# Ordering of the shared `misc` PSUM bank between the tensor engine's turn of attention outputs and its readers, in the hybrid attention and FP4 feed-forward kernel

A Trainium2 kernel in raw Bass, reviewed for correctness before it was run.

## The reference

~~~python
import numpy as np
import jax
import jax.numpy as jnp
def _softmax(x, axis=-1):
    return jax.nn.softmax(x, axis=axis)
def _gelu(x):
    return jax.nn.gelu(x, approximate=True)
def _silu(x):
    return jax.nn.silu(x)
def _sigmoid(x):
    return jax.nn.sigmoid(x)
def _layernorm(x, axis=-1, eps=1e-05):
    m = jnp.mean(x, axis=axis, keepdims=True)
    v = jnp.var(x, axis=axis, keepdims=True)
    return (x - m) / jnp.sqrt(v + eps)
def _scatter_add(tgt, idx, src, axis=0):
    return tgt.at[idx].add(src)
def _segment_sum(src, seg, n):
    return jax.ops.segment_sum(src, seg, n)
kernel_name = 'mk_hybrid_d1_jaxref_r4_96247f'
def setup_inputs(seed: int=0):
    np.random.seed(seed)
    _w = jnp.asarray
    def _L0_attn_a_setup():
        import jax, jax.numpy as jnp
        import numpy as np
        D_MODEL = 256
        NUM_HEADS = 16
        D_HEAD = D_MODEL // NUM_HEADS
        LN_EPS = 1e-05
        def apply_rope(x):
            L = x.shape[2]
            inv_freq = 1.0 / 10000.0 ** (jnp.arange(0, D_HEAD, 2, dtype=jnp.float32) / D_HEAD)
            freqs = jnp.arange(L, dtype=jnp.float32)[:, None] * inv_freq[None, :]
            sin = jnp.sin(freqs)[None, None]
            cos = jnp.cos(freqs)[None, None]
            x1 = x[..., ::2]
            x2 = x[..., 1::2]
            rot = jnp.stack([x1 * cos - x2 * sin, x1 * sin + x2 * cos], axis=-1)
            return rot.reshape(x.shape)
        key = jax.random.key(seed)
        ks = jax.random.split(key, 10)
        B, L = (4, 512)
        s = 1.0 / np.sqrt(D_MODEL)
        inp = {'x': jax.random.normal(ks[0], (B, L, D_MODEL), dtype=jnp.float32), 'ln_gamma': jnp.ones((D_MODEL,), jnp.float32), 'ln_beta': jnp.zeros((D_MODEL,), jnp.float32), 'Wq': jax.random.normal(ks[1], (D_MODEL, D_MODEL), jnp.float32) * s, 'bq': jnp.zeros((D_MODEL,), jnp.float32), 'Wk': jax.random.normal(ks[2], (D_MODEL, D_MODEL), jnp.float32) * s, 'bk': jnp.zeros((D_MODEL,), jnp.float32), 'Wv': jax.random.normal(ks[3], (D_MODEL, D_MODEL), jnp.float32) * s, 'bv': jnp.zeros((D_MODEL,), jnp.float32), 'Wo': jax.random.normal(ks[4], (D_MODEL, D_MODEL), jnp.float32) * s, 'bo': jnp.zeros((D_MODEL,), jnp.float32)}
        return inp
    _L0_attn_a_in = _L0_attn_a_setup()
    def _L0_attn_b_setup():
        import jax, jax.numpy as jnp
        import numpy as np
        D_MODEL = 256
        NHEAD = 16
        MAX_LEN = 512
        B, L = (2, 512)
        key = jax.random.key(seed)
        ks = jax.random.split(key, 6)
        s = 0.02
        inp = {'queries': jax.random.normal(ks[0], (B, L, D_MODEL), dtype=jnp.float32), 'Wq': jax.random.normal(ks[1], (D_MODEL, D_MODEL), dtype=jnp.float32) * s, 'bq': jnp.zeros((D_MODEL,), dtype=jnp.float32), 'Wk': jax.random.normal(ks[2], (D_MODEL, D_MODEL), dtype=jnp.float32) * s, 'bk': jnp.zeros((D_MODEL,), dtype=jnp.float32), 'Wv': jax.random.normal(ks[3], (D_MODEL, D_MODEL), dtype=jnp.float32) * s, 'bv': jnp.zeros((D_MODEL,), dtype=jnp.float32), 'Wo': jax.random.normal(ks[4], (D_MODEL, D_MODEL), dtype=jnp.float32) * s, 'bo': jnp.zeros((D_MODEL,), dtype=jnp.float32)}
        m = jnp.arange(2 * MAX_LEN - 1, dtype=jnp.float32)
        pb_row = -jnp.abs(MAX_LEN - 1 - m) / MAX_LEN
        inp['pos_bias'] = jnp.tile(pb_row[None, :], (NHEAD, 1))
        return inp
    _L0_attn_b_in = _L0_attn_b_setup()
    def _L0_ffn_setup():
        import jax, jax.numpy as jnp
        import numpy as np
        BLOCK = 16
        _GRID = jnp.array([0.0, 0.5, 1.0, 1.5, 2.0, 3.0, 4.0, 6.0], dtype=jnp.float32)
        _MID = jnp.array([0.25, 0.75, 1.25, 1.75, 2.5, 3.5, 5.0], dtype=jnp.float32)
        def fp4_quant_dequant(x):
            shape = x.shape
            xb = x.reshape(shape[:-1] + (shape[-1] // BLOCK, BLOCK))
            scale = jnp.max(jnp.abs(xb), axis=-1, keepdims=True) / 6.0
            scale = jnp.maximum(scale, jnp.float32(1e-12))
            xn = xb / scale
            idx = jnp.searchsorted(_MID, jnp.abs(xn))
            q = _GRID[idx] * jnp.sign(xn) * scale
            return q.reshape(shape)
        def fp4_linear(x, w):
            xq = fp4_quant_dequant(x)
            wq = fp4_quant_dequant(w)
            return jnp.einsum('bsk,nk->bsn', xq, wq)
        key = jax.random.key(seed)
        k1, k2, k3, k4 = jax.random.split(key, 4)
        H, I = (256, 704)
        x = jax.random.normal(k1, (4, 1024, H), dtype=jnp.float32)
        w_gate = jax.random.normal(k2, (I, H), dtype=jnp.float32) * 0.02
        w_up = jax.random.normal(k3, (I, H), dtype=jnp.float32) * 0.02
        w_down = jax.random.normal(k4, (H, I), dtype=jnp.float32) * 0.02
        return {'x': x, 'w_gate': w_gate, 'w_up': w_up, 'w_down': w_down}
    _L0_ffn_in = _L0_ffn_setup()
    _d = {'L0_attn_a_x': _L0_attn_a_in['x'], 'L0_attn_a_ln_gamma': _L0_attn_a_in['ln_gamma'], 'L0_attn_a_ln_beta': _L0_attn_a_in['ln_beta'], 'L0_attn_a_Wq': _L0_attn_a_in['Wq'], 'L0_attn_a_bq': _L0_attn_a_in['bq'], 'L0_attn_a_Wk': _L0_attn_a_in['Wk'], 'L0_attn_a_bk': _L0_attn_a_in['bk'], 'L0_attn_a_Wv': _L0_attn_a_in['Wv'], 'L0_attn_a_bv': _L0_attn_a_in['bv'], 'L0_attn_a_Wo': _L0_attn_a_in['Wo'], 'L0_attn_a_bo': _L0_attn_a_in['bo'], 'L0_attn_b_Wq': _L0_attn_b_in['Wq'], 'L0_attn_b_bq': _L0_attn_b_in['bq'], 'L0_attn_b_Wk': _L0_attn_b_in['Wk'], 'L0_attn_b_bk': _L0_attn_b_in['bk'], 'L0_attn_b_Wv': _L0_attn_b_in['Wv'], 'L0_attn_b_bv': _L0_attn_b_in['bv'], 'L0_attn_b_Wo': _L0_attn_b_in['Wo'], 'L0_attn_b_bo': _L0_attn_b_in['bo'], 'L0_attn_b_pos_bias': _L0_attn_b_in['pos_bias'], 'L0_ffn_w_gate': _L0_ffn_in['w_gate'], 'L0_ffn_w_up': _L0_ffn_in['w_up'], 'L0_ffn_w_down': _L0_ffn_in['w_down']}
    _x0 = _d['L0_attn_a_x']
    _d['L0_attn_a_x'] = jax.random.normal(jax.random.fold_in(jax.random.key(seed), 1), (16, 512, 256), dtype=_x0.dtype)
    del _x0
    return _d
def reference(L0_attn_a_x, L0_attn_a_ln_gamma, L0_attn_a_ln_beta, L0_attn_a_Wq, L0_attn_a_bq, L0_attn_a_Wk, L0_attn_a_bk, L0_attn_a_Wv, L0_attn_a_bv, L0_attn_a_Wo, L0_attn_a_bo, L0_attn_b_Wq, L0_attn_b_bq, L0_attn_b_Wk, L0_attn_b_bk, L0_attn_b_Wv, L0_attn_b_bv, L0_attn_b_Wo, L0_attn_b_bo, L0_attn_b_pos_bias, L0_ffn_w_gate, L0_ffn_w_up, L0_ffn_w_down):
    def _L0_attn_a_ref(x, ln_gamma, ln_beta, Wq, bq, Wk, bk, Wv, bv, Wo, bo):
        import jax, jax.numpy as jnp
        import numpy as np
        D_MODEL = 256
        NUM_HEADS = 16
        D_HEAD = D_MODEL // NUM_HEADS
        LN_EPS = 1e-05
        def apply_rope(x):
            L = x.shape[2]
            inv_freq = 1.0 / 10000.0 ** (jnp.arange(0, D_HEAD, 2, dtype=jnp.float32) / D_HEAD)
            freqs = jnp.arange(L, dtype=jnp.float32)[:, None] * inv_freq[None, :]
            sin = jnp.sin(freqs)[None, None]
            cos = jnp.cos(freqs)[None, None]
            x1 = x[..., ::2]
            x2 = x[..., 1::2]
            rot = jnp.stack([x1 * cos - x2 * sin, x1 * sin + x2 * cos], axis=-1)
            return rot.reshape(x.shape)
        B, L, _ = x.shape
        mu = jnp.mean(x, axis=-1, keepdims=True)
        var = jnp.mean(jnp.square(x - mu), axis=-1, keepdims=True)
        xn = (x - mu) * jax.lax.rsqrt(var + LN_EPS) * ln_gamma + ln_beta
        def heads(t):
            return t.reshape(B, L, NUM_HEADS, D_HEAD).transpose(0, 2, 1, 3)
        q = heads(xn @ Wq + bq)
        k = heads(xn @ Wk + bk)
        v = heads(xn @ Wv + bv)
        q = apply_rope(q)
        k = apply_rope(k)
        scores = jnp.einsum('bhid,bhjd->bhij', q, k) / jnp.sqrt(jnp.float32(D_HEAD))
        mask = jnp.tril(jnp.ones((L, L), jnp.float32))[None, None]
        scores = scores * mask + (1.0 - mask) * -1000000000.0
        probs = jax.nn.softmax(scores, axis=-1)
        out = jnp.einsum('bhij,bhjd->bhid', probs, v)
        out = out.transpose(0, 2, 1, 3).reshape(B, L, D_MODEL)
        out = out @ Wo + bo
        return x + out
    def _L0_attn_b_ref(queries, Wq, bq, Wk, bk, Wv, bv, Wo, bo, pos_bias):
        import jax, jax.numpy as jnp
        import numpy as np
        D_MODEL = 256
        NHEAD = 16
        MAX_LEN = 512
        B, L = (2, 512)
        Bq, L1, D = queries.shape
        L2 = L1
        H = NHEAD
        Dh = D // H
        q = queries @ Wq.T + bq
        k = queries @ Wk.T + bk
        v = queries @ Wv.T + bv
        q = q.reshape(Bq, L1, H, Dh).transpose(0, 2, 1, 3)
        k = k.reshape(Bq, L2, H, Dh).transpose(0, 2, 1, 3)
        v = v.reshape(Bq, L2, H, Dh).transpose(0, 2, 1, 3)
        idx = jnp.arange(L1)[:, None] - jnp.arange(L2)[None, :] + (L2 - 1)
        attn_mask = pos_bias[:, idx]
        scale = 1.0 / jnp.sqrt(jnp.asarray(Dh, dtype=q.dtype))
        scores = jnp.einsum('bhqd,bhkd->bhqk', q, k) * scale + attn_mask[None]
        attn = jax.nn.softmax(scores, axis=-1)
        heads = jnp.einsum('bhqk,bhkd->bhqd', attn, v)
        out = heads.transpose(0, 2, 1, 3).reshape(Bq, L1, D)
        return out @ Wo.T + bo
    def _L0_ffn_ref(x, w_gate, w_up, w_down):
        import jax, jax.numpy as jnp
        import numpy as np
        BLOCK = 16
        _GRID = jnp.array([0.0, 0.5, 1.0, 1.5, 2.0, 3.0, 4.0, 6.0], dtype=jnp.float32)
        _MID = jnp.array([0.25, 0.75, 1.25, 1.75, 2.5, 3.5, 5.0], dtype=jnp.float32)
        def fp4_quant_dequant(x):
            shape = x.shape
            xb = x.reshape(shape[:-1] + (shape[-1] // BLOCK, BLOCK))
            scale = jnp.max(jnp.abs(xb), axis=-1, keepdims=True) / 6.0
            scale = jnp.maximum(scale, jnp.float32(1e-12))
            xn = xb / scale
            idx = jnp.searchsorted(_MID, jnp.abs(xn))
            q = _GRID[idx] * jnp.sign(xn) * scale
            return q.reshape(shape)
        def fp4_linear(x, w):
            xq = fp4_quant_dequant(x)
            wq = fp4_quant_dequant(w)
            return jnp.einsum('bsk,nk->bsn', xq, wq)
        gate = fp4_linear(x, w_gate)
        y = fp4_linear(x, w_up)
        h = jax.nn.silu(gate) * y
        return fp4_linear(h, w_down)
    x = L0_attn_a_x
    x = x + _L0_attn_a_ref(_layernorm(x, axis=-1), L0_attn_a_ln_gamma, L0_attn_a_ln_beta, L0_attn_a_Wq, L0_attn_a_bq, L0_attn_a_Wk, L0_attn_a_bk, L0_attn_a_Wv, L0_attn_a_bv, L0_attn_a_Wo, L0_attn_a_bo)
    x = x + _L0_ffn_ref(_layernorm(x, axis=-1), L0_ffn_w_gate, L0_ffn_w_up, L0_ffn_w_down)
    x = x + _L0_attn_b_ref(_layernorm(x, axis=-1), L0_attn_b_Wq, L0_attn_b_bq, L0_attn_b_Wk, L0_attn_b_bk, L0_attn_b_Wv, L0_attn_b_bv, L0_attn_b_Wo, L0_attn_b_bo, L0_attn_b_pos_bias)
    x = x + _L0_ffn_ref(_layernorm(x, axis=-1), L0_ffn_w_gate, L0_ffn_w_up, L0_ffn_w_down)
    return x
_drawn_inputs = setup_inputs
def setup_inputs(seed=0):
    import zlib
    import numpy as np
    out = dict(_drawn_inputs(seed))
    spreads = {'L0_attn_a_ln_gamma': (1.0, 0.556),
     'L0_attn_a_ln_beta': (0.0, 0.1),
     'L0_attn_a_bq': (0.0, 0.8),
     'L0_attn_a_bk': (0.0, 0.8),
     'L0_attn_a_bv': (0.0, 0.1),
     'L0_attn_a_bo': (0.0, 0.1),
     'L0_attn_b_bq': (0.0, 0.8),
     'L0_attn_b_bk': (0.0, 0.8),
     'L0_attn_b_bv': (0.0, 0.475),
     'L0_attn_b_bo': (0.0, 0.1)}
    factors = {'L0_attn_b_Wq': 8.0,
     'L0_attn_b_Wk': 8.0,
     'L0_attn_b_Wv': 8.0,
     'L0_attn_b_Wo': 3.105,
     'L0_attn_b_pos_bias': 8.0}
    for name, (base, spread) in spreads.items():
        noise = np.random.default_rng([zlib.crc32(name.encode()), seed]).standard_normal(out[name].shape)
        drawn = base * np.exp(spread * noise) if base else spread * noise
        out[name] = jnp.asarray(drawn.astype(out[name].dtype))
    for name, factor in factors.items():
        out[name] = (out[name] * factor).astype(out[name].dtype)
    return out
~~~

## The kernel before

This version failed with a data race:

~~~text
PsumBankConflict: PSUM bank conflict (core 0): PE WRITE(a_misc) and the earlier DVE READ(a_misc) both use PSUM bank 7, partitions 0-31, and nothing orders them: the earlier instruction is DVE instruction #4392 and engine PE is only synchronized with DVE instructions through #4390. Two engines may not access one 2048-byte PSUM bank within the same 32-partition quadrant at the same time, reads included and whether or not their bytes overlap (here partitions 0-127 on DVE and 0-127 on PE): the bank is one single-ported RAM per partition and the hardware does not arbitrate. On trn2 the NEFF runs to completion and NRT reports TRAINIUM_NC_ERROR_TYPE_PSUM_COLLISION (NRT_EXEC_COMPLETED_WITH_ERR, code 1004), a colliding read can return corrupted data and a colliding Activation or DVE write is mostly dropped; measured for every pairing of a PE write, an Activation read or write and a DVE read or write in one block, clean across quadrants and across banks. Order the two with a semaphore wait, or put them on different banks. (neuron-cc's scheduler fences such pairs, in a pass concourse does not run; Tile serializes the accesses to each PSUM bank.)
Prior Instruction I-2645 : DVE TensorTensor wait:S[a_denom_done]>=254 out=[dt.float32@a_heads_out_set+448:[[1024, 128], [1, 64]]] in=[dt.float32@a_misc_set:[[512, 128], [32, 4], [1, 16]], dt.float32@a_denom_set+4:[[8, 128], [1, 4], [0, 16]]] op=AluOpType.mult  update:S[a_unit_done]++1
[cut]
~~~

Parts that the change does not touch are left out, as marked.

~~~python
import concourse.bass as bass
from concourse import mybir
from contextlib import ExitStack
FP32 = mybir.dt.float32
BF16 = mybir.dt.bfloat16
ALU = mybir.AluOpType
ACT = mybir.ActivationFunctionType
AX = mybir.AxisListType
P = 128
B, L, D = 16, 512, 256
H = 16
DH = D // H
NT = L // P
DT = D // P
HT = H // DT
G = 4
VW = 32
UNITS = (H // G) * NT
STEPS = UNITS * G
TAB = L + L - P
NPART = 3
Q_PARTS = (0, 0, 1, 1, 0, 2)
K_PARTS = (0, 1, 0, 1, 2, 0)
SLOTS = len(Q_PARTS)
KROWS = SLOTS * DH
LOADS = 16 * 2 * SLOTS
RING = 4
LAG = 4
O_FIRST = 9
O_LAST = O_FIRST + NT - 1
O_TURN = O_LAST + 2
V_SLOT = (0, 4)
Z_SLOT = (8, 28)
HEADS_SLOT = (12, 16)
OUT_SLOT = (20, 24)
ITEM_SLOT = (32, 40, 48, 56)
TAIL = OUT_SLOT[1] + 2
ACT_EVERY = {True: 0, False: 4}
LN_EPS = 1e-5
SCALE = 0.25
MASKED = -4e9
F = 704
BLK = 16
FT = (F + P - 1) // P
HALF = F // 2
NTOK = B * L // P
NGU = 2 * F // P
ROUND = float(2 ** 22)
UNTIE = 1.0 - 2.0 ** -23
# ... lines 50 to 54 left out
def prepare_weights(nc, w_gate, w_up, w_down, wgu_t, wd_t, ident):
    sems = []
    with ExitStack() as ctx:
        ctx.callback(release, nc, sems)
        def sb(name, shape, dt=FP32):
            return ctx.enter_context(nc.sbuf_tensor(name, shape, dt))
        def sem(name):
            sems.append(nc.alloc_semaphore(name))
# ... lines 63 to 70 left out
        tp = [ctx.enter_context(nc.psum_tensor(f"w_tp{i}", [P, 4, P], FP32)) for i in range(2)]
# ... lines 72 to 152 left out
def attention(nc, name, rotary, x_src, x_dst, scratch, ident, w, vecs, tables):
    sems = []
    with ExitStack() as ctx:
        ctx.callback(release, nc, sems)
        def sb(n, shape, dt=FP32):
            return ctx.enter_context(nc.sbuf_tensor(f"{name}_{n}", shape, dt))
        def sem(n):
            sems.append(nc.alloc_semaphore(f"{name}_{n}"))
            return sems[-1]
        def ps(n, shape):
            return ctx.enter_context(nc.psum_tensor(f"{name}_{n}", shape, FP32))
# ... lines 164 to 213 left out
        o_copied, o_turned = sem("o_copied"), sem("o_turned")
        denom_done, unit_done = sem("denom_done"), sem("unit_done")
        ht_done, ht_copied = sem("ht_done"), sem("ht_copied")
        out_proj, out_added = sem("out_proj"), sem("out_added")
# ... lines 218 to 223 left out
        HI = 5 if rotary else 1
        items = [("q", 0), ("k", 0), ("q", 1), ("k", 1)]
        NI = len(items)
# ... lines 227 to 231 left out
        def shifts(b, n):
# ... lines 233 to 235 left out
            return at(b, STEPS - STEPS // every, n - n // every), at(b, STEPS // every, n // every)
        def since(eng, sem, value):
            if not isinstance(value, int) or value > 0:
                eng.wait_ge(sem, value)
# ... lines 240 to 314 left out
        def _(pool):
# ... lines 316 to 343 left out
            def take_residual(p):
                pool.wait_ge(normed, at(p, norms, norms))
                since(pool, res_done, p)
                other = y[:, :, :] if rotary else bo
                pool.tensor_tensor(res_next[:, :, :], x_in[:, :, :], other, ALU.add).then_inc(res_taken, 1)
            def residual(b):
                pool.wait_ge(res_taken, b + 1)
                since(pool, out_added, at(b, 2, 0))
                if rotary:
                    pool.tensor_tensor(x_res[:, :, :], res_next[:, :, :], bo, ALU.add).then_inc(res_done, 1)
# ... lines 354 to 373 left out
        def _(dve):
# ... lines 375 to 385 left out
            def norm_apply(p, k, source, out):
                dve.wait_ge(rstd_done, at(p, norms, k + 1))
                since(dve, res_taken, p)
                for t in range(NT):
                    ins = dve.tensor_scalar(out[:, t, :], source[:, t, :], mv[:, k, t, 0:1], rstd[:, k, t:t + 1],
# ... lines 391 to 405 left out
            def split_rest(p, i):
                dve.wait_ge(hi_done, at(p, NI, i + 1))
                since(dve, lo_done, at(p, NI, i))
                dve.tensor_tensor(rest[:, :], qk[:, :], parts[:, i % 2, 0, :], ALU.subtract).then_inc(rest_done, 1)
            def split_low(p, i):
# ... lines 411 to 425 left out
            def bias_max(b, n):
# ... lines 427 to 429 left out
                by_dve, by_act = shifts(b, n - RING + 1)
                since(dve, act_shifted if on_act(n) else dve_shifted, by_act if on_act(n) else by_dve)
                dve.wait_ge(scored, at(b, STEPS, n + 1))
                dve.sem_inc(gate, 1)
# ... lines 434 to 437 left out
            def shift(b, n):
                m = n % STEPS
                keys = width(m // G)
                since(dve, turned, at(b, STEPS, n - RING + 1))
                dve.wait_ge(biased_done, at(b, STEPS, n + 1))
                dve.tensor_scalar(shifted[:, m % RING, 0:keys], biased[:, m % RING, 0:keys],
                                  top[:, m % RING:m % RING + 1], None, ALU.subtract).then_inc(dve_shifted, 1)
            def normalise(b, v):
                g, qt = v % UNITS // NT, v % NT
                turned_o = misc[:, 0:P].rearrange("p (j d) -> p j d", j=G)
                dve.wait_ge(o_turned, at(b, UNITS, v + 1))
                dve.reciprocal(denom[:, v % 2, :], turned_o[:, :, DH]).then_inc(denom_done, 1)
                dve.wait_ge(denom_done, at(b, UNITS, v + 1))
                dve.tensor_tensor(heads_out[:, qt, g * G * DH:(g + 1) * G * DH].rearrange("p (j d) -> p j d", j=G),
                                  turned_o[:, :, 0:DH],
                                  denom[:, v % 2, :].unsqueeze(2).to_broadcast([P, G, DH]), ALU.mult)\
                    .then_inc(unit_done, 1)
            def add_out(b, k):
                if k == 0:
# ... lines 457 to 476 left out
            def body(b, kind):
                for s in range(TAIL if kind.tail else STEPS):
                    if kind.runs(s):
                        bias_max(b, s)
                    if kind.runs(s - 1) and not on_act(s - 1):
                        shift(b, s - 1)
                    if s % G == O_TURN % G and kind.runs(s - O_TURN):
                        normalise(b, (s - O_TURN) // G)
                    if kind.runs(0) and not kind.first:
                        if s == 0:
# ... lines 487 to 511 left out
        def _(act):
            def copy_zt(p, j):
                if j == 0:
                    since(act, v_proj, at(p, 2, 0))
                act.wait_ge(zt_done, at(p, DT, j + 1))
                if rotary:
                    act.activation(zt[:, j, :], misc[:, :], ACT.Identity, scale=vec["gamma"][:, j:j + 1],
                                   bias=vec["beta"][:, j:j + 1]).then_inc(zt_copied, 1)
                else:
                    act.activation(zt[:, j, :], misc[:, :], ACT.Copy).then_inc(zt_copied, 1)
            def split_high(p, i):
                kind, t = items[i]
                if not rotary:
                    act.wait_ge(proj_done, at(p, NI, i + 1))
                    since(act, rest_done, at(p, NI, i))
                    act.activation(qk[:, :], misc[:, :], ACT.Identity, bias=vec["b" + kind][:, t:t + 1])\
                        .then_inc(qk_ready, 1)
                act.wait_ge(qk_ready, at(p, NI, i + 1))
                since(act, parts_saved[i % 2], at(p, 16 * NI // 2, 16 * (i // 2)))
                act.activation(parts[:, i % 2, 0, :], qk[:, :], ACT.Copy).then_inc(hi_done, 1)
            def split_mid(p, i):
                act.wait_ge(rest_done, at(p, NI, i + 1))
                act.activation(parts[:, i % 2, 1, :], rest[:, :], ACT.Copy).then_inc(mid_done, 1)
            def shift(b, n):
                m = n % STEPS
                keys = width(m // G)
                since(act, turned, at(b, STEPS, n - RING + 1))
                act.wait_ge(biased_done, at(b, STEPS, n + 1))
                act.activation(shifted[:, m % RING, 0:keys], biased[:, m % RING, 0:keys], ACT.Identity,
                               scale=-1.0, bias=top[:, m % RING:m % RING + 1]).then_inc(act_shifted, 1)
            def exps(b, n):
                m = n % STEPS
                u = m // G
                keys = width(u)
                if m % G == 0:
                    since(act, pv_done, at(b, UNITS, n // G - 1))
                act.wait_ge(turned, at(b, STEPS, n + 1))
                act.activation(probs[:, u % 2, m % G, 0:keys // P, :],
                               t_ps[m % 2][:, 0:keys].rearrange("p (k q) -> p k q", q=P),
                               ACT.Exp, scale=-1.0 if on_act(m) else 1.0).then_inc(probs_ready, 1)
            def copy_o(b, v):
                act.wait_ge(pv_done, at(b, UNITS, v + 1))
                act.activation(o_sb[:, :], o_ps[:, 0:P], ACT.Copy).then_inc(o_copied, 1)
            def place_late_values(b):
                act.wait_ge(pv_done, at(b, UNITS, 0))
                act.wait_ge(v_ready, at(b, 2, 2))
                act.activation(values[:, :, H - G:H, 0:DH], late_values[:, :, :, :], ACT.Copy).then_inc(late_ready, 1)
            def copy_heads(b, j):
                act.wait_ge(ht_done, at(b, DT, j + 1))
                act.activation(heads_t[:, j, :], misc[:, :], ACT.Copy).then_inc(ht_copied, 1)
            act.wait_ge(const_loaded, n_const)
            for j in range(DT):
                copy_zt(0, j)
            for i in range(NI):
                split_high(0, i)
                split_mid(0, i)
            if not rotary:
                for n in range(2 * H):
                    act.wait_ge(flipped, n + 1)
                    act.activation(table[:, n // 2, (n % 2) * (TAB // 2):(n % 2 + 1) * (TAB // 2)],
                                   s_ps[n % 2][:, 0:TAB // 2], ACT.Copy, scale=1.0 / SCALE)\
                        .then_inc(flip_copied, 1)
            def body(b, kind):
                for s in range(TAIL if kind.tail else STEPS):
                    if kind.runs(s - LAG):
                        exps(b, s - LAG)
                    if kind.runs(s - 1) and on_act(s - 1):
                        shift(b, s - 1)
                    n = s - (O_LAST + 1)
                    if n % G == 0 and kind.runs(n):
                        copy_o(b, n // G)
                    if s == 11 and kind.runs(0) and not kind.first:
                        place_late_values(b)
                    for j in range(DT):
                        if s == HEADS_SLOT[j] and not kind.first:
                            copy_heads(b - 1, j)
                    if kind.prep:
                        for j in range(DT):
                            if s == Z_SLOT[j]:
                                copy_zt(b + 1, j)
                        for i in range(NI):
                            if s == ITEM_SLOT[i] + HI:
                                split_high(b + 1, i)
                            if s == min(ITEM_SLOT[i] + HI + 2, STEPS - 1):
                                split_mid(b + 1, i)
            bodies(act, body)
        @block.tensor
        def _(pe):
            def turn_z(p, j):
                pe.wait_ge(normed, at(p, norms, norms))
                for t in range(NT):
                    ins = pe.transpose(misc[:, t * P:(t + 1) * P], z[:, t, j * P:(j + 1) * P], ident[:, :])
                ins.then_inc(zt_done, 1)
            def project(p, i, n):
                kind, t = items[i]
                pe.wait_ge(zt_copied, at(p, DT, DT))
                wt = weight[kind + "s" * n]
                for j in range(DT):
                    ins = pe.matmul(misc[:, :], wt[:, j, t * P:(t + 1) * P], zt[:, j, :],
                                    start=(j == 0), stop=(j == DT - 1))
                ins.then_inc(proj_done, 1)
            def project_v(p, k):
                for t in range(2):
                    for j in range(DT):
                        ins = pe.matmul(misc[:, t * D:(t + 1) * D], zt[:, j, (2 * k + t) * P:(2 * k + t + 1) * P],
                                        weight["v"][:, j, :], start=(j == 0), stop=(j == DT - 1))
                ins.then_inc(v_proj, 1)
            def score(b, n):
                u = n // G
                head, keys = (u // NT) * G + n % G, width(u)
                t, h, qt = head // HT, head % HT, u % NT
                if n == 0:
                    pe.wait_ge(stack_loaded[0], at(b, LOADS, LOADS))
                if n == STEPS // 2:
                    pe.wait_ge(stack_loaded[1], at(b, LOADS, LOADS))
                since(pe, biased_done, at(b, STEPS, n - RING + 1))
                pe.matmul(s_ps[n % RING][:, 0:keys], q_stack[t][:, h, qt * P:(qt + 1) * P], k_stack[t][:, h, 0:keys],
                          start=True, stop=True).then_inc(scored, 1)
            def turn(b, n):
                m = n % STEPS
                since(pe, probs_ready, at(b, STEPS, n - 1))
                by_dve, by_act = shifts(b, n + 1)
                pe.wait_ge(act_shifted if on_act(m) else dve_shifted, by_act if on_act(m) else by_dve)
                for k in range(width(m // G) // P):
                    ins = pe.transpose(t_ps[m % 2][:, k * P:(k + 1) * P],
                                       shifted[:, m % RING, k * P:(k + 1) * P], ident[:, :])
                ins.then_inc(turned, 1)
            def weigh(b, v, k):
                u = v % UNITS
                tiles = width(u) // P
                if k == 0:
                    since(pe, o_copied, at(b, UNITS, v))
                    pe.wait_ge(probs_ready, at(b, STEPS, G * v + G))
                    if u == UNITS - NT:
                        since(pe, late_ready, b if v >= 0 else b - 1)
                if k < tiles:
                    for j in range(G):
                        ins = pe.matmul(o_ps[VW * j:VW * (j + 1), 0:P], values[:, k, (u // NT) * G + j, :],
                                        probs[:, u % 2, j, k, :], start=(k == 0), stop=(k == tiles - 1),
                                        tile_position=(0, VW * j))
                    if k == tiles - 1:
                        ins.then_inc(pv_done, 1)
            def turn_o(b, v):
                pe.wait_ge(o_copied, at(b, UNITS, v + 1))
                pe.transpose(misc[:, 0:P], o_sb[:, :], ident[:, :]).then_inc(o_turned, 1)
            def turn_heads(b, j):
                for t in range(NT):
                    ins = pe.transpose(misc[:, t * P:(t + 1) * P], heads_out[:, t, j * P:(j + 1) * P], ident[:, :])
                ins.then_inc(ht_done, 1)
            def project_out(b, k):
                pe.wait_ge(ht_copied, at(b, DT, DT))
                for t in range(2):
                    for j in range(DT):
                        ins = pe.matmul(misc[:, t * D:(t + 1) * D], heads_t[:, j, (2 * k + t) * P:(2 * k + t + 1) * P],
                                        weight["o"][:, j, :], start=(j == 0), stop=(j == DT - 1))
                ins.then_inc(out_proj, 1)
            def slot_reader(b, s, kind):
                if kind.runs(0) and not kind.first and s in V_SLOT:
                    return v_ready, at(b, 2, V_SLOT.index(s) + 1)
                if not kind.first and s in HEADS_SLOT:
                    return ht_copied, at(b - 1, DT, HEADS_SLOT.index(s) + 1)
                if not kind.first and s in OUT_SLOT:
                    return out_added, at(b - 1, 2, OUT_SLOT.index(s) + 1)
                if kind.prep and s in Z_SLOT:
                    return zt_copied, at(b + 1, DT, Z_SLOT.index(s) + 1)
                if kind.prep and s >= ITEM_SLOT[0]:
                    m = (s - ITEM_SLOT[0]) // 4
                    if rotary:
                        return roped, at(b + 1, 2 * NI, m + 1)
                    if m % 2 == 0:
                        return qk_ready, at(b + 1, NI, m // 2 + 1)
                return None
            pe.wait_ge(const_loaded, n_const)
            pe.wait_ge(set_up, 6)
            for j in range(DT):
                since(pe, zt_copied, j)
                turn_z(0, j)
            for i in range(NI):
                for n in range(uses):
                    since(pe, roped if rotary else qk_ready, uses * i + n)
                    project(0, i, n)
            pe.wait_ge(roped if rotary else qk_ready, uses * NI)
            for k in range(2):
                since(pe, v_ready, k)
                project_v(0, k)
            if not rotary:
                for n in range(2 * H):
                    if n >= 2:
                        pe.wait_ge(flip_copied, n - 1)
                    pe.matmul(s_ps[n % 2][:, 0:TAB // 2], flip[:, :],
                              table[:, n // 2, (n % 2) * (TAB // 2):(n % 2 + 1) * (TAB // 2)],
                              start=True, stop=True).then_inc(flipped, 1)
                pe.wait_ge(flip_copied, 2 * H)
            pe.wait_ge(v_ready, 2)
            def body(b, kind):
                for s in range(TAIL if kind.tail else STEPS):
                    if kind.runs(s):
                        score(b, s)
                    if kind.runs(s - LAG):
                        turn(b, s - LAG)
                    n = s - O_FIRST
                    if kind.runs(n):
                        weigh(b, n // G, n % G)
                    if s % G == O_TURN % G and kind.runs(s - O_TURN):
                        reader = slot_reader(b, s - 2, kind)
                        if reader:
                            pe.wait_ge(*reader)
                        turn_o(b, (s - O_TURN) // G)
                    if s % G == 0 and slot_reader(b, s, kind):
                        n = s - 2 - O_TURN
                        if kind.runs(n):
                            pe.wait_ge(unit_done, at(b, UNITS, n // G + 1))
                        before = slot_reader(b, s - 4, kind)
                        if not kind.runs(n) and before:
                            pe.wait_ge(*before)
                        for k in range(2):
                            if s == V_SLOT[k] and not kind.first and kind.runs(0):
                                project_v(b, k)
                            if s == OUT_SLOT[k] and not kind.first:
                                project_out(b - 1, k)
                        for j in range(DT):
                            if s == HEADS_SLOT[j] and not kind.first:
                                turn_heads(b - 1, j)
                            if s == Z_SLOT[j] and kind.prep:
                                turn_z(b + 1, j)
                        for i in range(NI):
                            for n in range(uses):
                                if kind.prep and s == ITEM_SLOT[i] + 4 * n:
                                    project(b + 1, i, n)
            bodies(pe, body)
def feed_forward(nc, name, x_src, x_dst, ident, wgu_t, wd_t):
    sems = []
    with ExitStack() as ctx:
        ctx.callback(release, nc, sems)
        def sb(n, shape, dt=FP32):
            return ctx.enter_context(nc.sbuf_tensor(f"{name}_{n}", shape, dt))
        def sem(n):
            sems.append(nc.alloc_semaphore(f"{name}_{n}"))
            return sems[-1]
        def ps(n, shape):
            return ctx.enter_context(nc.psum_tensor(f"{name}_{n}", shape, FP32))
        XB, HB = 2 * D // BLK, F // BLK
        x_in, x_res, x_out = sb("x_in", [P, 2, D]), sb("x_res", [P, 2, D]), sb("x_out", [P, 2, D])
        stats, mv = sb("stats", [P, 2, 6]), sb("mv", [P, 2, 2])
        eps2, power2, var_eps, rstd = (sb(n, [P, 2]) for n in ("eps2", "power2", "var_eps", "rstd"))
        z, z_norm, z_mag, z_big, z_sum, z_q, z_dq = (
            sb(n, [P, 2 * D]) for n in ("z", "z_norm", "z_mag", "z_big", "z_sum", "z_q", "z_dq"))
        z_amax, z_scale, z_inv = (sb(n, [P, XB]) for n in ("z_amax", "z_scale", "z_inv"))
        z_t = sb("z_t", [P, 2, DT, P])
        gated = sb("gated", [P, 2, HALF])
        h, h_norm, h_mag, h_big, h_sum, h_q = (
            sb(n, [P, F]) for n in ("h", "h_norm", "h_mag", "h_big", "h_sum", "h_q"))
        h_amax, h_inv = (sb(n, [P, HB]) for n in ("h_amax", "h_inv"))
        h_scale = sb("h_scale", [P, 2, HB])
        h_dq = sb("h_dq", [P, 2, FT * P])
        h_t = sb("h_t", [P, FT, P])
        gate_ps = [ps(f"gate{a}", [P, 512]) for a in range(2)]
        up_ps = [ps(f"up{a}", [P, 512]) for a in range(2)]
        ht_ps = ps("ht", [P, 8, P])
        down_ps = ps("down", [P, 512])
        zt_ps = ps("zt", [P, 2, DT, P])
        set_up = sem("set_up")
        x_loaded = sem("x_loaded")
        res_loaded, stored = ([sem(f"{n}{c}") for c in range(2)] for n in ("res_loaded", "stored"))
        z_stats, z_aggr, eps_added, rstd_done, z_done = (
            sem(n) for n in ("z_stats", "z_aggr", "eps_added", "rstd_done", "z_done"))
        z_step, z_normed, z_magged, z_bigged, z_summed, z_rounded, z_ready = (
            sem(n) for n in ("z_step", "z_normed", "z_magged", "z_bigged", "z_summed", "z_rounded", "z_ready"))
        z_turned, z_copied = sem("z_turned"), sem("z_copied")
        gate_done, up_done, silu_done, h_done = (sem(n) for n in ("gate_done", "up_done", "silu_done", "h_done"))
        h_step, h_normed, h_magged, h_bigged, h_summed, h_rounded, h_ready = (
            sem(n) for n in ("h_step", "h_normed", "h_magged", "h_bigged", "h_summed", "h_rounded", "h_ready"))
        h_turned, h_copied, down_done, added = (sem(n) for n in ("h_turned", "h_copied", "down_done", "added"))
        gate, dma_gate = sem("gate"), sem("dma_gate")
        block = ctx.enter_context(nc.Block())
        pairs = NTOK // 2
        src_pair = x_src.rearrange("b (t p) d -> (b t) p d", p=P).rearrange("(n c) p d -> n p c d", c=2)
        src_tile = x_src.rearrange("b (t p) d -> (b t) p d", p=P)
        dst_tile = x_dst.rearrange("b (t p) d -> (b t) p d", p=P)
        def blocks(tile):
            return tile.rearrange("p (n k) -> p n k", k=BLK)
        def spread(v):
            return v.unsqueeze(2).to_broadcast([P, v.shape[1], BLK])
        def run(eng, slot):
            for t in range(2):
                slot(t, t, 0)
            with eng.Fori(1, pairs - 2) as i:
                for c in range(2):
                    slot(2 * i + c, c, i)
            for t in range(2 * (pairs - 2), NTOK + 2):
                slot(t, t % 2, t // 2)
        def has(t, least, most):
            return not isinstance(t, int) or least <= t <= most
        @block.sync
        def _(sp):
            def load_pair(i):
                sp.dma_start(x_in[:, :, :], src_pair[i, :, :, :]).then_inc(x_loaded, 16)
            for c in range(2):
                sp.sem_inc(stored[c], 16)
            load_pair(0)
            sp.wait_ge(z_done, 1)
            load_pair(1)
            def slot(t, c, i):
                if has(t, 0, NTOK - 1):
                    if has(t, 2, NTOK - 1):
                        sp.wait_ge(added, t - 1)
                        sp.sem_inc(dma_gate, 1)
                    sp.dma_start(x_res[:, c, :], src_tile[t, :, :]).then_inc(res_loaded[c], 16)
                if c == 0 and has(t, 0, 2 * (pairs - 3)):
                    sp.wait_ge(z_done, i + 2)
                    sp.sem_inc(dma_gate, 1)
                    load_pair(i + 2)
                if has(t, 2, NTOK + 1):
                    sp.wait_ge(added, t - 1)
                    sp.sem_inc(dma_gate, 1)
                    sp.dma_start(dst_tile[t - 2, :, :], x_out[:, c, :]).then_inc(stored[c], 16)
            run(sp, slot)
            for c in range(2):
                sp.wait_ge(stored[c], 16 * pairs + 16)
        @block.gpsimd
        def _(pool):
            pool.memset(eps2[:, :], LN_EPS).then_inc(set_up, 1)
            pool.memset(power2[:, :], -0.5).then_inc(set_up, 1)
            pool.memset(h_dq[:, :, F:FT * P], 0.0).then_inc(set_up, 1)
            pool.wait_ge(set_up, 3)
            def z_rstd(i):
                pool.wait_ge(z_aggr, i + 1)
                pool.tensor_tensor(var_eps[:, :], mv[:, :, 1], eps2[:, :], ALU.add).then_inc(eps_added, 1)
                pool.wait_ge(eps_added, i + 1)
                pool.tensor_tensor(rstd[:, :], var_eps[:, :], power2[:, :], ALU.pow).then_inc(rstd_done, 1)
            def z_add(i):
                pool.wait_ge(z_bigged, i + 1)
                pool.tensor_tensor(z_sum[:, :], z_norm[:, :], z_big[:, :], ALU.add).then_inc(z_summed, 1)
            def h_scale_back(t, c):
                pool.wait_ge(h_rounded, t + 1)
                pool.tensor_tensor(blocks(h_dq[:, c, 0:F]), blocks(h_q[:, :]), spread(h_scale[:, c, :]), ALU.mult)\
                    .then_inc(h_ready, 1)
            def h_add(t):
                pool.wait_ge(h_bigged, t + 1)
                pool.tensor_tensor(h_sum[:, :], h_norm[:, :], h_big[:, :], ALU.add).then_inc(h_summed, 1)
            z_rstd(0)
            z_add(0)
            z_rstd(1)
            def slot(t, c, i):
                if has(t, 1, NTOK):
                    h_scale_back(t - 1, 1 - c)
                if c == 1 and has(t, 1, 2 * (pairs - 3) + 1):
                    z_rstd(i + 2)
                if c == 0 and has(t, 0, 2 * (pairs - 2)):
                    z_add(i + 1)
                if has(t, 0, NTOK - 1):
                    h_add(t)
            run(pool, slot)
        @block.vector
        def _(dve):
            def z_norm_stats(i):
                dve.wait_ge(x_loaded, 16 * i + 16)
                for c in range(2):
                    ins = dve.bn_stats(stats[:, c, :], x_in[:, c, :])
                ins.then_inc(z_stats, 1)
                dve.wait_ge(z_stats, i + 1)
                dve.sem_inc(gate, 1)
                for c in range(2):
                    ins = dve.bn_aggr(mv[:, c, :], stats[:, c, :])
                ins.then_inc(z_aggr, 1)
            def z_apply(i, first=False):
                dve.wait_ge(rstd_done, i + 1)
                for c in range(2):
                    ins = dve.tensor_scalar(z[:, c * D:(c + 1) * D], x_in[:, c, :], mv[:, c, 0:1], rstd[:, c:c + 1],
                                            ALU.subtract, ALU.mult)
                ins.then_inc(z_done, 1)
                dve.wait_ge(z_done, i + 1)
                dve.tensor_reduce(out=z_amax[:, :], in_=blocks(z[:, :]), op=ALU.max, axis=AX.X,
                                  apply_absolute_value=True).then_inc(z_step, 1)
                if not first:
                    dve.wait_ge(z_ready, i)
                dve.wait_ge(z_step, at(i, 3, 1))
                dve.tensor_scalar(z_scale[:, :], z_amax[:, :], 1.0 / 6.0, 1e-12, ALU.mult, ALU.max).then_inc(z_step, 1)
                dve.wait_ge(z_step, at(i, 3, 2))
                dve.reciprocal(z_inv[:, :], z_scale[:, :]).then_inc(z_step, 1)
            def z_divide(i):
                dve.wait_ge(z_step, at(i, 3, 3))
                dve.scalar_tensor_tensor(out=blocks(z_norm[:, :]), in0=blocks(z[:, :]), scalar=UNTIE,
                                         in1=spread(z_inv[:, :]), op0=ALU.mult, op1=ALU.mult).then_inc(z_normed, 1)
            def z_grid(i):
                dve.wait_ge(z_magged, i + 1)
                dve.tensor_scalar(z_big[:, :], z_mag[:, :], ROUND, ROUND + 8.0, ALU.mult, ALU.max)\
                    .then_inc(z_bigged, 1)
            def z_round(i, first=False):
                dve.wait_ge(z_summed, i + 1)
                dve.tensor_tensor(z_q[:, :], z_sum[:, :], z_big[:, :], ALU.subtract).then_inc(z_rounded, 1)
                if not first:
                    dve.wait_ge(z_turned, i)
                dve.wait_ge(z_rounded, i + 1)
                dve.tensor_tensor(blocks(z_dq[:, :]), blocks(z_q[:, :]), spread(z_scale[:, :]), ALU.mult)\
                    .then_inc(z_ready, 1)
            def h_product(t, a):
                dve.wait_ge(silu_done, at(t, 2, a + 1))
                dve.wait_ge(up_done, at(t, 2, a + 1))
                dve.tensor_tensor(h[:, a * HALF:(a + 1) * HALF], gated[:, a, :], up_ps[a][:, 0:HALF], ALU.mult)\
                    .then_inc(h_done, 1)
            def h_round(t, first):
                dve.wait_ge(h_summed, t + 1)
                if not first:
                    dve.wait_ge(h_ready, t)
                dve.tensor_tensor(h_q[:, :], h_sum[:, :], h_big[:, :], ALU.subtract).then_inc(h_rounded, 1)
            def h_divide(t, c):
                dve.wait_ge(h_done, at(t, 2, 2))
# ... lines 920 to 1059 left out
def build(nc, io):
    x1, x2, x3 = (nc.dram_tensor(f"x_after_{n}", (B, L, D), FP32, kind="Internal").ap() for n in ("a", "ffn", "b"))
    scratch = [nc.dram_tensor(f"qk_parts{i}", (NPART, P, L), BF16, kind="Internal").ap() for i in range(4)]
    with ExitStack() as ctx:
        ident = ctx.enter_context(nc.sbuf_tensor("ident", [P, P], FP32))
        wgu_t = ctx.enter_context(nc.sbuf_tensor("wgu_t", [P, DT, 2 * F], FP32))
        wd_t = ctx.enter_context(nc.sbuf_tensor("wd_t", [P, FT, D], FP32))
# ... lines 1067 to 1077 left out
def rotation_tables():
# ... lines 1079 to 1083 left out
    return (np.ascontiguousarray(np.tile(cos, (HT, 1)).astype(np.float32)),
            np.ascontiguousarray(np.tile(sin, (HT, 1)).astype(np.float32)))
def kernel(**inputs):
# ... lines 1087 to 1107 left out
    io = {k: nc.dram_tensor("in_" + k, v.shape, FP32, kind="ExternalInput").ap() for k, v in arrays.items()}
    io["out"] = nc.dram_tensor("out", (B, L, D), FP32, kind="ExternalOutput").ap()
# ... lines 1110 to 1113 left out
~~~

## The change

Both attention passes use one PSUM bank, `misc`, for the turned attention outputs and, in the steps between, for projections, head turns and output projections. Before each `turn_o` the tensor engine waits for whichever reader used the bank last. If a side job ran two steps earlier, that is the job's reader. Otherwise it is now the vector engine's `normalise` of the previous unit, followed through `unit_done`.

~~~diff
--- before.py
+++ after.py
@@ -715,8 +715,10 @@
                     if s % G == O_TURN % G and kind.runs(s - O_TURN):
                         reader = slot_reader(b, s - 2, kind)
                         if reader:
                             pe.wait_ge(*reader)
+                        else:
+                            since(pe, unit_done, at(b, UNITS, (s - O_TURN) // G))
                         turn_o(b, (s - O_TURN) // G)
                     if s % G == 0 and slot_reader(b, s, kind):
                         n = s - 2 - O_TURN
                         if kind.runs(n):
~~~

## The check

The check is the build for the chip, then a run in the instruction-level simulator with its race detector on. The run must end, and the outputs must be finite and agree with the reference within bounds. The ways it can end:

A. it passes
B. a data race: two accesses to the same memory (SBUF, PSUM or DRAM) that nothing orders, a PSUM bank conflict among them
C. a semaphore race: a wait that different increments can meet, or an increment or clear that is not ordered with a wait and can change what the wait sees
D. deadlock or hang: instructions wait on each other for ever, whether the build finds the cycle, the simulator stops, or the run times out
E. NaN or inf turns up in an output or on the way
F. wrong values: finite, but they differ from the reference by more than the check allows
G. a read of memory that was never written or still holds another tile's data, or an access out of bounds
H. the build refuses the kernel: no space, an operand or instruction that the hardware rules do not allow, or a check of the builder such as low-precision accumulation
I. the chip stops the program with an error

## The review, before the run

**The reported pair.** The DVE read waits for `denom_done>=254` and writes `heads_out` at element 448, which is qt=1, g=3. That makes it unit 13 of batch 15, or v=-3 in the tail (b=16, step 2). The PE write it collides with is `turn_o` for v=-2 at tail step 6.

In the full bodies the order came indirectly. At s=18, for example, `turn(b, 14)` waits for a DVE shift that follows `normalise(0)` in DVE order. The tail has no `turn` after step 3, so this indirect order ends there.

**Count of the new wait.** `normalise(v)` raises `unit_done` once, to 16b+v+1. The new line waits for `at(b, UNITS, (s - O_TURN) // G)`, which is 16b+v, so it asks exactly that unit v-1 has been read.
- Tail s=2 waits for 253, s=6 for 254 and s=10 for 255.
- Heads slot 12 then waits for 256 through the existing `pe.wait_ge(unit_done, ...)`.
- Only DVE raises `unit_done`, once per unit and in order, so no other increment can meet the wait.

**Is `unit_done` the right reader whenever `reader` is None?** A side job writes `misc` only if `slot_reader(b, s, kind)` is not None. With no job at s-2, the last user is therefore the `turn_o` at s-4.

The exception is the first `turn_o` of a pass (b=0, s=14). There the wait value is 0 and `since` skips it, while `turn_z(1, 0)` used the bank at s=8. ACT reads that in `copy_zt` at its step 8, before `copy_o` at its step 13. `turn_o` waits for `o_copied`, so ACT's order closes this.

**With a reader.** The job itself waited for `unit_done` of the `turn_o` two steps before it, and `turn_o` then waits for the job's reader. That chain is complete. In the tail, slots 16, 20 and 24 have `kind.runs(n)` false and use `before`: `ht_copied`, `ht_copied`, `out_added`. Safe.

**Bodies by kind.** The last body has no prep, so steps 10, 30, 34 and onward now take the new wait. In the non-rotary loop slots 36, 44, 52 and 60 are empty, so steps 38, 46, 54 and 62 take it with a register value. Existing slot waits already use that form on the same semaphore.

**Deadlock.** PE step s now needs DVE step s-4. That step needs `scored` and `o_turned` from PE steps no later than s-4. Existing slot waits are tighter, needing a `normalise` only two steps back. At tail s=6 the needed `normalise(-3)` depends on PE's `turn_o` at s=2. No cycle.

**Other PSUM banks.** `s_ps` reuse waits for `biased_done` of n-4. `t_ps` reuse waits for `probs_ready` of n-2. `o_ps` waits for `o_copied`. In the non-rotary setup the flips wait for `flip_copied`, and all 32 are waited for before scoring. Four, two, one and one banks make eight.

**`o_sb` reuse.** In the rotary tail, `copy_o(-2)` waits for `pv_done` from PE s=3, after `turn_o(-3)` at s=2. `copy_o(-1)` waits for PE s=8, after `turn_o(-2)` at s=6. For `copy_o(-3)`, `exps(b, -3)` on ACT first waits for a `turn` at PE tail s=1, later than `turn_o(-4)`. Safe.

**`heads_out`, `probs`, late values.** `turn_heads` follows `unit_done`, `exps` waits for `pv_done` two units back, and `late_ready` counts b for batch b. Safe.

**Numerics and memory.** The change adds only a wait, so no value, shape or write moves.

**Least trust.** The earlier run stopped in the tail of the first attention. The first feed-forward, the non-rotary attention with its ACT shifts, and the second feed-forward come after that point, and parts of them are not shown. A further unordered pair there is the main remaining risk, followed by FP4 rounding differences.

Chances: A 0.77, B 0.10, C 0.02, D 0.03, E 0.01, F 0.04, G 0.01, H 0.01, I 0.01.
Forecast: A.

## The result

The version passed the check.

## Why

**What changed the outcome.** The two versions differ only in the `else` branch. The earlier one stopped on a PSUM bank conflict over `a_misc`, and the later one ran to the end with outputs in bounds. The added wait therefore closes the reported conflict, and the detector found no other fault anywhere in the run.

**Where the order was missing.** The reported DVE read waits for `denom_done>=254` and writes `heads_out` at offset 448 (qt=1, g=3). That is `normalise` for v=-3, at step 2 of the tail (b=16). The next tensor-engine write to `misc` in code order is `turn_o` for v=-2, at step 6.

Step 4 has no job in the tail, so `slot_reader(b, s - 2, kind)` is None and the old code waited for no reader of `misc`; the `o_copied` wait in `turn_o` follows ACT and not this DVE read. The last `turn` is at tail step 3. It waits for the shift of n=63, which DVE issues at its tail step 0, before that `normalise`.

One unit earlier was still safe. `turn` at tail step 2 waits for the shift of n=62, issued at DVE step 63, after the `normalise` at step 62. This explains why the conflict first showed at v=-3. The PE instruction's own text is cut, so naming it `turn_o` comes from this count.

**What orders it now.** `since(pe, unit_done, at(b, UNITS, (s - O_TURN) // G))` waits for 253, 254 and 255 at tail steps 2, 6 and 10. `unit_done` is raised by the multiply in `normalise`, the last instruction to read the turned tile. At step 12, `turn_heads` waits for 256 through the older `pe.wait_ge(unit_done, at(b, UNITS, n // G + 1))`.

**Slips that would have broken it (not run).**
- Waiting for one more, v+1. In code order the wait stands before `turn_o(v)`, and `turn_o(v)` raises the `o_turned` that `normalise(v)` needs before it raises `unit_done`. The tensor engine would wait for DVE, and DVE for the tensor engine: a deadlock at v=0.
- Waiting on `denom_done` at the same count. The reciprocal raises it, while the multiply is still to read `misc`. The reported pair would stay unordered.

**The other users of `misc`.**
- Where a job ran two steps earlier, `pe.wait_ge(*reader)` covers its reader, and the job itself had waited for `unit_done`.
- In tail slots 16, 20 and 24, `before` names the previous job's reader.
- At the first `turn_o` of a pass the wait value is 0 and is skipped. ACT issues `copy_zt` at step 8 and `copy_o` at step 13, and `turn_o` waits for `o_copied`.

**`o_sb`.** For a unit with one or two tiles, `pv_done` precedes the previous `turn_o`, so it does not protect the buffer by itself. The `exps` before `copy_o` waits for a later `turn`, which does.

**What stays open.** The definitions of `at`, `kind.runs` and `width` are left out above. The value 254 and the offset 448 agree with the counts used here. The earlier run ended inside the first attention pass, so the later passes and the numerics rest on the one passing run. It does not show which of their waits is indispensable.

## On a chip

The page "PSUM — Partial Sum Buffer" of the Trainium skill says that a collision lets the program finish with status 1004 and can corrupt reads, and the code now orders the reported pair by a semaphore raised on the reading instruction itself. Whether the simulator's `Exp` and `pow` results match a chip closely enough for these bounds is shown nowhere above, and no chip run is shown.

## The review in hindsight

The forecast was right. The deciding step was to recover unit v=-3 at tail step 2 from `denom_done>=254` and offset 448, and then to see that "The tail has no `turn` after step 3, so this indirect order ends there."

From there the review checked that `unit_done` names the right last reader whenever `reader` is None. It treated the first `turn_o` of a pass as an exception and closed it through ACT's order. The `o_sb` check was also careful: for `copy_o(-3)` it used the wait in `exps` instead of relying on `pv_done`.

There is one small gap. The review's chain covers the jobs that a `turn_o` follows, and its list covers the tail slots, but neither covers the job at s=8 of the first body, which has `kind.runs(n)` false and no `before`. What protects `turn_z(1, 0)` there is `pe.wait_ge(v_ready, 2)` ahead of the body, which the review did not name.

## What to carry to other kernels

When a wait is conditional on a side job having run, ask who read the buffer last when no job ran, and look first at the first body and the tail. An order that holds only through some other instruction's wait ends where that instruction stops being issued, as `turn` does in the tail here. Take the wait from the semaphore on the last reading instruction of each engine that reads, and count its value so that it asks for the previous use and not the one about to be issued. For PSUM, check by bank and 32-partition quadrant and include reads, as the PSUM page of the Trainium skill says.
